# A change to a kernel

A Trainium2 kernel in raw Bass. Each change is traced through the code before it is run; then its result is given, and at the end why.

## The inputs

From the reference program:

~~~python
kernel_name = 'mk_gnn_preln_d4_gnn_r16_3ef119'
~~~

The reference program's inputs, by name, type and shape:

~~~text
x: float32 [6250, 128]
src: int32 [100000]
dst: int32 [100000]
edge_attr_32: float32 [100000, 32]
edge_attr_32_n2: float32 [100000, 32]
edge_attr_64: float32 [100000, 64]
edge_attr_64_n2: float32 [100000, 64]
edge_type_16: int32 [100000]
edge_weight: float32 [100000]
L0_gnn_eps: float32 [1]
L1_gnn_W_node: float32 [128, 128]
L1_gnn_b_node: float32 [128]
L1_gnn_conv_weight: float32 [3, 128, 128]
L1_gnn_w_ih: float32 [384, 128]
L1_gnn_w_hh: float32 [384, 128]
L1_gnn_b_ih: float32 [384]
L1_gnn_b_hh: float32 [384]
L2_gnn_weight: float32 [8, 128, 128]
L2_gnn_comp: float32 [16, 8]
L2_gnn_attn_w1: float32 [320, 128]
L2_gnn_attn_b1: float32 [128]
L2_gnn_attn_w2: float32 [128, 1]
L2_gnn_attn_b2: float32 [1]
L2_gnn_update: float32 [128, 128]
L3_gnn_W: float32 [128, 128]
L3_gnn_b: float32 [128]
~~~

## The kernel

This version passes the check below. Parts that the changes do not touch are left out, as marked.

~~~python
from contextlib import ExitStack, nullcontext
import concourse.bass as bass
from concourse import mybir
ALU = mybir.AluOpType
ACT = mybir.ActivationFunctionType
AX = mybir.AxisListType
F32 = mybir.dt.float32
BF16 = mybir.dt.bfloat16
I32 = mybir.dt.int32
U32 = mybir.dt.uint32
P = 128
D = 128
N = 6250
E = 100000
GN = 4
NG = -(-N // (P * GN))
NT = -(-N // P)
NP = NT * P
BLK = -(-N // P)
PAD_NODE = BLK * P - 1
R, B = 16, 8
LAYERS = 3
DE, DA = 64, 32
NN_FULL = N // P
N_REST = N - NN_FULL * P
BANK = 512
LN_EPS = 1e-5
TB = 112
# ... lines 29 to 34 stand in the diff
RD = 32
NRD = S // RD
RING = 64
FEED = ET // RD
ROW_B, ROW_SLOT, ROW_TILE = 0, 32, 64
QUAD = 4
QA = 16
SC = 7
SW = SC * P
LEAD = 4
MR = 8
SLOTS = 4
GS = 4
W1 = D + 1
EW_P, EW_C = 125, 16
EW_N = E // EW_P
EW_CHUNKS = EW_N // EW_C
EW_PIECE = 4
CNT_PIECES = ((0, 3), (3, 5), (5, 7))
KC_PIECE = 8
PB = 8
PLACES = ET // PB
CH = 4
KC = P // CH
HB = BLK + 1
C_MAX = (TB * P + (CH - 1) * BLK) // CH
T3_TB, T3_NB = 99, 8
T3 = T3_TB * T3_NB
S3 = T3 + BLK - 1
FULL3 = S3 // RD
ASIDE = T3 * KC
B4 = 4
HALF = NRD // 2
CHUNKS = NB * KC
PASS_L0, PASS_L1, PASS_L2, PASS_L3 = 0, 1, 1 + LAYERS, 2 + LAYERS
PASS_PLACE = PASS_L1
PASS_ORDER = {PASS_L1 + 1: (0, 4), PASS_L1 + 2: (4, NB)}
SORT_AT = 1
PLACE_AT = 1
KEY3_AT, LIST3_AT, LAST_AHEAD = 8, 14, 22
XT, XC = 3 * GN, 4
LN0, N0, G0, G1, G2, N2, N3 = range(7)
SCT = {G0: 0, G1: 4, G2: 14}
def tile_at(step):
    t = step * 2 * TB // (HALF * RD)
    return t if (step + 1) * 2 * TB // (HALF * RD) > t else None
def gnn_kernel(nc, a, out):
    assert S == NRD * RD and BLK + 8 <= RING <= BLK + RD and RING & RING - 1 == 0
    assert NB * C_MAX <= ASIDE and C_MAX <= P * KC and T3 * KC + NB * P * KC < 1 << 17
    assert NRD % 2 == 0 and T3_TB <= P
    with ExitStack() as ctx:
        def sb(name, shape, dt=F32):
            return ctx.enter_context(nc.sbuf_tensor(name, shape, dt))
        def sem(name):
            return ctx.enter_context(nc.semaphore(name))
        def dram(name, shape, dt=F32):
            return nc.dram_tensor(name, shape, dt, kind="Internal").ap()
        h_rows = dram("h_rows", (NP, D))
        t_rows = dram("t_rows", (BLK * P * R, D))
        tab_i = dram("tab_i", (ET, 3 * P), I32)
        tab_d = dram("tab_d", (ET, 2 * P), I32)
        ew_flat = dram("ew_flat", (EP,))
        q_flat = dram("q_flat", (ET * BLK,))
        by_src = dram("by_src", (ASIDE + NB * P * KC, CH))
        ps = ctx.enter_context(nc.psum_tensor("ps", [P, 8, BANK], F32))
        two = ps[:, :, :].rearrange("p (k b) c -> p k (b c)", b=2)
        irow = sb("irow", [P, P])
# ... lines 102 to 105 left out
        before = sb("before", [P, P])
# ... lines 107 to 140 left out
        G = sb("G", [P, RING, W1])
        M = sb("M", [P, MR, P])
        Gs = sb("Gs", [P, GS, D])
        g_flat = G[:, :, :].rearrange("p u c -> p (u c)")
        cst = g_flat[0:2, 0:3 * P].bitcast(I32).rearrange("p (k c) -> p k c", k=3)
        rel = sb("rel", [P, S])
        ix_src = sb("ix_src", [P, T3], U32)
        w_l = sb("w_l", [P, S3])
        b_i = sb("b_i", [P, S], I32)
        rl = sb("rl", [P, ET], BF16)
# ... lines 151 to 170 left out
        src_f = gate[:, 3 * NB * P:3 * NB * P + ET]
        hs_eq = gate[0:TB, NB * P:NB * P + NB * P // 2].bitcast(BF16).rearrange("p (b c) -> p b c", b=NB)
        hs_t = sb("hs_t", [P, S3])
        pk = sb("pk", [P, ET])
        pos = sb("pos", [P, ET], I32)
        ix_t = pos[:].bitcast(U32)
# ... lines 177 to 198 left out
        hi_f = gate[:, 0:ET]
        lo_i = gate[:, ET:2 * ET].bitcast(I32)
        lo_f = hs_t[:, 0:ET]
        hi_m = sorting[:, 0:2 * B4 * P].rearrange("p (q k c) -> p q k c", q=2, k=B4)
        lo_m = sorting[:, 2 * B4 * P:4 * B4 * P].rearrange("p (q k c) -> p q k c", q=2, k=B4)
        above = gate[:, ET:ET + KC * HB].rearrange("p (k h) -> p k h", k=KC)
        cix_f = sb("cix_f", [P, KC])
        rel3 = hs_t
        ix_d = ix_src
# ... lines 208 to 215 left out
        conv_raw = big[:, 0:LAYERS * D].rearrange("p (l d) -> p l d", l=LAYERS)
# ... lines 217 to 219 left out
        convT = big[:, 10 * D:13 * D].rearrange("p (l d) -> p l d", l=LAYERS)
# ... lines 221 to 232 left out
        wc = sb("wc", [P, LAYERS, 3 * D])
# ... lines 234 to 251 left out
        a_l = pk
        by_rel = sorting[:, 0:4 * QA * R].rearrange("p (k s r) -> p k s r", k=4, r=R)
        rows3 = sorting[0:T3_TB, 4 * QA * R:4 * QA * R + T3_NB * P].rearrange("p (b c) -> p b c", b=T3_NB)
        ix3_i = gate[:, 0:T3].bitcast(I32)
# ... lines 256 to 298 left out
        s_zero = sem("s_zero")
        s_zact = sem("s_zact")
        s_att = sem("s_att")
        s_eg = sem("s_eg")
        s_eix = sem("s_eix")
        s_m = sem("s_m")
        s_g = [sem(f"s_g{u}") for u in range(RD)]
        s_mm = sem("s_mm")
        s_gs = sem("s_gs")
        s_add = sem("s_add")
        s_hold = [sem(f"s_hold{k}") for k in range(3)]
        s_var = sem("s_var")
        s_rs = sem("s_rs")
        s_ln = sem("s_ln")
        s_hg = sem("s_hg")
        s_hst = sem("s_hst")
        s_hs = [sem("s_hs0"), sem("s_hs1")]
        s_a1 = sem("s_a1")
        s_a2 = sem("s_a2")
        s_a3 = sem("s_a3")
        s_a4 = sem("s_a4")
        s_a5 = sem("s_a5")
        s_a6 = sem("s_a6")
        s_a7 = sem("s_a7")
        s_a8 = sem("s_a8")
        s_a9 = sem("s_a9")
        s_a10 = sem("s_a10")
        s_te = [sem("s_te0"), sem("s_te1")]
        s_ts = [sem("s_ts0"), sem("s_ts1")]
        s_tm = sem("s_tm")
        s_aw = sem("s_aw")
        s_arr = [sem(f"s_arr{k}") for k in range(3 + LAYERS)]
        per = {
            "ln": (1, 1, 0, 0, 1, 1, 0),
            "a1": (0, 1, 0, 0, 0, 0, 1),
            "a3": (0, 1, 3, 3, 3, 1, 1),
            "a4": (0, 1, 3, 3, 3, 0, 0),
            "a5": (0, 1, 1, 1, 1, 0, 0),
            "a6": (0, 1, 1, 1, 0, 0, 1),
            "a7": (0, 0, 0, 0, 1, 1, 0),
            "a8": (0, 0, 2, 2, 2, 0, 1),
            "a2": (0, 1, 0, 0, 0, 1, 1),
            "a10": (0, 1, 1, 1, 1, 0, 0),
            "a9": (0, 0, 0, 0, 1, 0, 0),
            "hst": (1, 0, 0, 0, 1, 1, 0),
        }
        def b(name, phase):
            return 1 + NG * sum(per[name][:phase])
        def stores(phase):
            return b("hst", phase)
        def unrolled(stages):
            deep = max(lag for lag, _ in stages)
            for s in range(NG + deep):
                for lag, step in stages:
                    if 0 <= s - lag < NG:
                        step(s - lag)
        def rounds(eng, r0, r1):
            return nullcontext(r0) if r1 == r0 + 1 else eng.Fori(r0, r1)
        def tiles(g):
            return NT - (NG - 1) * GN if isinstance(g, int) and g == NG - 1 else GN
        def group(t, g):
            return t[:, bass.ds(g * GN, tiles(g)), :]
        def feat(g):
            return HT[:, bass.ds(g * GN * P, tiles(g) * P)]
        def sums(g):
            return sumT[:, g * GN * P:(g * GN + tiles(g)) * P]
# ... lines 365 to 371 stand in the diff
            return 16 * (TWO_STORES[phase] * ((NG + 1 - q) // 2) + (done + 1 - q) // 2)
        def bank(k, g):
            return ps[:, k, 0:tiles(g) * P]
        def table_parts(i, c0, c1):
            for c in range(c0, c1):
                t = i * GN + c // 4
                if t < BLK:
                    yield t, c % 4
        Z_AT, N_AT = {G0: 2, G1: 2, G2: 3}, {G0: 3, G1: 3, G2: 2}
        PARTS = ((0, 4), (4, 10), (10, 16))
        L1_PASSES = range(PASS_L1, PASS_L1 + LAYERS)
        N_LOADS = 25
        TABLES_D, TABLES_I = 6, 8
        LN0_FIRST = XT // GN
        block = ctx.enter_context(nc.Block())
        rows_of = h_rows.rearrange("(t p) d -> p t d", p=P)
        def tile_table(eng, to, name, done):
            eng.dma_start(to[0:FULL, :], a[name][0:FULL * P].rearrange("(t c) -> t c", c=P)).then_inc(done, 16)
            eng.dma_start(to[FULL:FULL + 1, 0:REST],
                          a[name][FULL * P:E].rearrange("(t c) -> t c", t=1)).then_inc(done, 16)
        @block.sync
        def _(sp):
            for s in (s_hst, *s_ts):
                sp.sem_inc(s, 16)
            sp.wait_ge(s_pad, 1)
            for k in range(XC - 1):
                at = slice(k * XT, (k + 1) * XT)
                sp.dma_start(X[:, at, :], a["x"][k * XT * P:(k + 1) * XT * P].rearrange("(t p) d -> p t d", p=P)) \
                    .then_inc(s_x[k], 16)
            at = (XC - 1) * XT
            sp.dma_start(X[:, at:NN_FULL, :], a["x"][at * P:NN_FULL * P].rearrange("(t p) d -> p t d", p=P)) \
                .then_inc(s_x[XC - 1], 16)
            sp.dma_start(X[0:N_REST, NN_FULL, :], a["x"][NN_FULL * P:N]).then_inc(s_x[XC - 1], 16)
            sp.dma_start(eps_c[:], a["L0_gnn_eps"].rearrange("(a o) -> a o", a=1).broadcast_to((P, 1))).then_inc(s_eps, 16)
            for k, name in enumerate(("dst", "src", "edge_type_16")):
                tile_table(sp, tab_i[:, k * P:(k + 1) * P], name, s_tabi)
            sp.dma_start(tab_i[FULL:FULL + 1, :].rearrange("t (k c) -> t k c", k=3)[:, :, REST:P],
                         cst[0:1, :, 0:P - REST]).then_inc(s_tabi, 16)
            sp.dma_start(tab_i[FULL + 1:ET, :], cst[:, :, :].rearrange("t k c -> t (k c)")).then_inc(s_tabi, 16)
            sp.dma_start(ew_flat[E:EP].rearrange("(p c) -> p c", p=11), zf[0:11, 0:32]).then_inc(s_ews, 16)
            sp.dma_start(by_src[0:ASIDE].rearrange("c k -> (c k)").rearrange("(p k c) -> p k c", p=P, c=T3_TB),
                         zf[:, 0:T3_TB].rearrange("p (k c) -> p k c", k=1).broadcast_to((P, T3_NB, T3_TB))) \
                .then_inc(s_zd, 16)
            sp.wait_ge(s_tabi, 16 * TABLES_I)
            for k in range(2):
                sp.dma_start(rows_i[:, k], tab_i[:, k * P:(k + 1) * P].rearrange("(b p) c -> p b c", p=TB)) \
                    .then_inc(s_rows, 16)
            def h_store(phase, src, ready, at):
                def one(i):
                    sp.wait_ge(ready, i + at + 1)
                    sp.dma_start(rows_of[:, bass.ds(i * GN, tiles(i)), :], src(i)).then_inc(s_hst, 16)
                with sp.Fori(0, NG - 1) as i:
                    one(i)
                one(NG - 1)
# ... lines 426 to 432 stand in the diff
                with sp.Fori(0, FEED) as r:
# ... lines 434 to 450 stand in the diff
                    for t in range(i * GN + 2 * h, min(BLK, i * GN + 2 * h + 2)):
                        for e in range(2):
                            sp.wait_ge(s_te[e], 1 + 2 * (t + 1))
                        sp.dma_start(t_out[:, t, :], t_buf[t % 2]).then_inc(s_ts[t % 2], 16)
                return step
            def rows_out(i):
                sp.wait_ge(s_hg, b("ln", G2) + i + 1)
                sp.dma_start(group(rows_of, i), HG[:, 0:tiles(i), :]).then_inc(s_hst, 16)
            unrolled([(4, table_out(0)), (2, rows_out), (4, table_out(1))])
            for q in range(4):
                sp.wait_ge(s_sct[q], 16 * (CHUNKS // 4))
# ... lines 462 to 468 stand in the diff
                sp.dma_start(out_of[:, i * GN:(i + 1) * GN, :], HS2[i % 2][:, :, :]).then_inc(s_hs[i % 2], 16)
            sp.wait_ge(s_a6, b("a6", N3) + NG)
            sp.dma_start(out[NN_FULL * P:N], HS2[(NG - 1) % 2][0:N_REST, NN_FULL - (NG - 1) * GN, :]) \
                .then_inc(s_hs[(NG - 1) % 2], 16)
            for q in range(2):
                sp.wait_ge(s_hs[q], two_stores(q, N3))
        @block.gpsimd
        def _(pool):
            for s in (s_rs, s_ln):
                pool.sem_inc(s, 1)
            nc.gpsimd.iota(irow[:], [[1, P]], base=0, channel_multiplier=0,
                           allow_small_or_imprecise_dtypes=True)
            nc.gpsimd.iota(icol[:], [[0, 1]], base=0, channel_multiplier=1,
                           allow_small_or_imprecise_dtypes=True)
            nc.gpsimd.iota(tcol[:], [[TB, NB]], base=0, channel_multiplier=1,
                           allow_small_or_imprecise_dtypes=True)
            nc.gpsimd.iota(srow[:], [[1, SW]], base=0, channel_multiplier=0,
                           allow_small_or_imprecise_dtypes=True).then_inc(s_iota, 1)
            nc.gpsimd.iota(ccol[:], [[1, KC]], base=0, channel_multiplier=KC,
                           allow_small_or_imprecise_dtypes=True)
            nc.gpsimd.iota(aside[:], [[P * KC, NB]], base=ASIDE, channel_multiplier=0,
                           allow_small_or_imprecise_dtypes=True)
            nc.gpsimd.iota(tcol3[:], [[T3_TB, T3_NB]], base=0, channel_multiplier=1,
                           allow_small_or_imprecise_dtypes=True)
            nc.gpsimd.iota(thr3[:], [[KC * T3_TB, T3_NB]], base=KC - 1, channel_multiplier=KC,
                           allow_small_or_imprecise_dtypes=True).then_inc(s_iota, 1)
            def gather(to, table, ix):
                return nc.gpsimd.indirect_dma_start(to, None, table, bass.IndirectOffsetOnAxis(ap=ix, axis=0))
            def gather_pass(k, t0, t1, table, ix):
                for t in range(t0, t1):
                    if t % 4 == 0 and t >= RD:
                        pool.wait_ge(s_arr[k], t + 4 - RD)
                    if t % 4 == 0 and t + 3 >= RING:
                        if k in L1_PASSES:
                            pool.wait_ge(s_gs, (k - PASS_L1) * S + t + 3 - RING + BLK)
                        else:
                            pool.wait_ge(s_mm, k * S + t + 3 - RING + BLK)
                    gather(G[:, t % RING, 0:D], table, ix[:, t:t + 1]).then_inc(s_g[t % RD], 16)
            def deviation(phase, i):
                at = slice(i * GN, i * GN + tiles(i))
                pool.wait_ge(s_var, b("ln", phase) + i + 1)
                nc.gpsimd.tensor_tensor(rstd[:, at], var_e[:, at], mhalf[:, 0:tiles(i)], ALU.pow).then_inc(s_rs, 1)
                pool.wait_ge(s_rs, b("ln", phase) + i + 1)
                nc.gpsimd.tensor_tensor(nbias[:, at], nmean[:, at], rstd[:, at], ALU.mult).then_inc(s_ln, 1)
            placed = [0]
            def scatter(n):
                for c in range(placed[0], min(CHUNKS, placed[0] + n)):
                    v, k = divmod(c, KC)
                    nc.gpsimd.indirect_dma_start(
                        by_src, bass.IndirectOffsetOnAxis(ap=cix[:, c:c + 1], axis=0),
                        chunks[:, v, k * CH:(k + 1) * CH], None).then_inc(s_sct[c % 4], 16)
                placed[0] = min(CHUNKS, placed[0] + n)
            for i in range(LN0_FIRST):
                deviation(LN0, i)
            pool.wait_ge(s_tix, 1)
            pool.wait_ge(s_tabd, 16 * TABLES_D)
            for i in range(NG):
                if i < SC:
                    gather(T_i[:, i, :], tab_d, tix[:, i:i + 1]).then_inc(s_tg[0], 16)
                if i >= LN0_FIRST:
                    deviation(LN0, i)
            pool.wait_ge(s_ix, 1)
# ... lines 531 to 537 stand in the diff
                deviation(N0, i)
                if i < SC:
                    gather(E_w[:, i, :], ew_flat.rearrange("(t c) -> t c", c=P), tix[:, i:i + 1]).then_inc(s_tg[1], 16)
            for l in range(LAYERS):
# ... lines 542 to 548 stand in the diff
                    pool.wait_ge(s_cix, done)
                    pool.wait_ge(s_part, 2 + done)
                for i in range(NG):
                    if per["ln"][ph]:
                        deviation(ph, i)
                    scatter(SCT[ph])
            pool.wait_ge(s_hst, 16 * b("hst", N2))
            pool.wait_ge(s_eix, 1)
            for c in range(2):
                gather(erps[:, c * D:(c + 1) * D], h_rows, eix_u[:, c:c + 1]).then_inc(s_eg, 16)
            scatter(CHUNKS)
            for q in range(2):
                pool.wait_ge(s_ts[q], 16 * (1 + (BLK + 1 - q) // 2))
            pool.wait_ge(s_ix, 2)
            gather_pass(PASS_L2, 0, LIST3_AT * RD - RD, t_rows, ix_t)
            pool.wait_ge(s_tix, 2)
            for q in range(4):
                pool.wait_ge(s_sct[q], 16 * (CHUNKS // 4))
# ... lines 567 to 573 stand in the diff
                nc.gpsimd.memset(HTA[:, lo:hi], 0.0).then_inc(s_zero, 1)
            unrolled([(0, lambda i: deviation(N2, i)), (2, clean3)])
            pool.wait_ge(s_ix, 3)
            pool.wait_ge(s_hst, 16 * stores(N3))
            gather_pass(PASS_L3, 0, T3, h_rows, ix_d)
        @block.tensor
        def _(pe):
            units = [0]
            def unit():
                units[0] += 1
                pe.wait_ge(s_rdy, units[0])
            def mm(dst, lhsT, rhs, start=True, stop=True):
                return nc.tensor.matmul(dst, lhsT, rhs, start=start, stop=stop, skip_group_check=True)
            def one_round(k, r, n, extra=None, steps=RD):
                lists = b_i if k != PASS_L3 else b3_i
                _, at_g = nc.values_load_multi_w_load_instructions(
                    lists[ROW_SLOT:ROW_SLOT + 1, bass.ds(r * RD, steps)], engines=[mybir.EngineType.PE],
                    min_val=0, max_val=RING - 1,
                    skip_runtime_bounds_check_because="a slot is a tile's number modulo RING")
                _, upto = nc.values_load_multi_w_load_instructions(
                    lists[ROW_TILE:ROW_TILE + 1, bass.ds(r * (RD // QUAD), steps // QUAD)],
                    engines=[mybir.EngineType.PE], min_val=1, max_val=T3)
                for u in range(steps):
                    s = r * RD + u
                    if u % QUAD == 0:
                        pe.wait_ge(s_arr[k], upto[u // QUAD])
                    pe.wait_ge(s_add, k * S + s + 1)
                    pe.wait_ge(s_m, k * S + s + 1)
                    rows_u = G[:, bass.ds(at_g[u], 1), 0:n].rearrange("p t d -> p (t d)")
                    mm(ps[:, u % SLOTS, 0:n], M[:, u % MR, :], rows_u).then_inc(s_mm, 1)
                    if extra:
                        extra(r, u)
            def round_by_feature(k, r, extra=None):
                for u in range(RD):
                    s = r * RD + u
                    pe.wait_ge(s_add, k * S + s + 1)
                    pe.wait_ge(s_m, k * S + s + 1)
                    pe.wait_ge(s_gs, (k - PASS_L1) * S + s + 1)
                    mm(ps[:, u % SLOTS, 0:P], Gs[:, u % GS, :], M[:, u % MR, :]).then_inc(s_mm, 1)
                    if extra:
                        extra(r, u)
            def pass_by_feature(k, r0, r1, extra=None):
                with rounds(pe, r0, min(r1, FEED)) as r:
                    round_by_feature(k, r, extra)
                for r in range(max(r0, FEED), r1):
                    round_by_feature(k, r, extra)
            def gather_pass(k, r0, r1, n, extra=None):
                with rounds(pe, r0, min(r1, FEED)) as r:
                    one_round(k, r, n, extra)
                for r in range(max(r0, FEED), r1):
                    one_round(k, r, n, extra)
            def added(steps):
                pe.wait_ge(s_add, SLOTS + steps)
            def staircase(k0, k1, tb, nb, steps):
                unit()
                for c in range(SC):
                    for t in range(nb):
                        mm(ps[:, k1, c:c + 1], cmp[0:tb, t, c * P:(c + 1) * P], ones_b[0:tb, 0:1],
                           start=t == 0, stop=t == nb - 1)
                for t in range(nb):
                    mm(two[:, k0, 0:BANK], ones_b[0:tb, :], cmp[0:tb, t, 0:BANK], start=t == 0, stop=t == nb - 1)
                    last = mm(two[:, k0, BANK:steps], ones_b[0:tb, :], cmp[0:tb, t, BANK:steps],
                              start=t == 0, stop=t == nb - 1)
                last.then_inc(s_tr, 1)
            def by_step(k, of):
                for c in range(SC):
                    last = nc.tensor.transpose(two[:, k, c * P:(c + 1) * P], of(c), ident[:])
                return last
            def by_edge(k, tiles):
                unit()
                for t in range(NB):
                    at = t * TB if t < 4 else BANK + (t - 4) * TB
                    last = nc.tensor.transpose(two[:, k, at:at + TB], tiles[:, t, :], ident[0:TB, 0:TB])
                last.then_inc(s_tr, 1)
            def turn(i, dst, src, done):
                for j in range(tiles(i)):
# ... lines 650 to 653 left out
            for s in (s_a1, s_a3, s_a5, s_a9, s_pm):
                pe.sem_inc(s, 1)
# ... lines 656 to 661 left out
            gather_pass(PASS_L0, 0, SORT_AT, D)
# ... lines 663 to 666 left out
            for l in range(LAYERS):
# ... lines 668 to 672 left out
            for l in range(LAYERS):
                last = mm(ps[:, 4 + l, 0:3 * D], convT[:, l, :], ihT)
            last.then_inc(s_tr, 1)
            gather_pass(PASS_L0, SORT_AT, NRD, D)
            added((PASS_L0 + 1) * S)
# ... lines 678 to 711 left out
            def place(r, u):
                v = u // PB
                j = (r - PLACE_AT) * (RD // PB) + v
                if u % PB == 3 and not (isinstance(j, int) and j >= PLACES):
                    pe.wait_ge(s_oh, j + 1)
                    mm(ps[:, 4 + v % 2, 0:PB * BLK], before_b[:], oh[:, v % 2, :]).then_inc(s_rk, 1)
            def order(i, rr, u):
# ... lines 719 to 722 left out
                if isinstance(i, int) and 2 * i + part >= NB:
# ... lines 724 to 737 left out
            for l in range(LAYERS):
                pe.wait_ge(s_a10, b("a10", G0 + l))
                k = PASS_L1 + l
# ... lines 741 to 743 left out
                elif k == PASS_L1 + 1:
# ... lines 745 to 764 left out
                def gru_back(i):
                    pe.wait_ge(s_a8, b("a8", ph) + 2 * i + 2)
                    if l < LAYERS - 1:
# ... lines 768 to 788 left out
                if l < LAYERS - 1:
# ... lines 790 to 804 left out
            gather_pass(PASS_L2, 0, KEY3_AT, W1)
# ... lines 806 to 811 left out
            gather_pass(PASS_L2, KEY3_AT, LIST3_AT, W1)
# ... lines 813 to 818 left out
            gather_pass(PASS_L2, LIST3_AT, NRD, W1)
            added((PASS_L2 + 1) * S)
            def n2_mm(i):
                if i >= 2:
                    pe.wait_ge(s_a2, b("a2", N2) + i - 1)
                for j in range(tiles(i)):
                    last = mm(ps[:, i % 2, j * D:(j + 1) * D], HT[:, bass.ds((i * GN + j) * P, P)], upd[:])
# ... lines 826 to 828 left out
            gather_pass(PASS_L3, 0, FULL3, W1)
            one_round(PASS_L3, FULL3, W1, steps=S3 - FULL3 * RD)
            added(PASS_L3 * S + S3)
# ... lines 832 to 836 left out
            def n3_mm(i):
# ... lines 838 to 840 left out
                for j in range(tiles(i)):
# ... lines 842 to 845 left out
        def _(dve):
# ... lines 847 to 873 left out
            for s in (s_var, s_a6, s_a7, s_a8, s_te[1]):
                dve.sem_inc(s, 1)
            dve.sem_inc(s_add, SLOTS)
# ... lines 877 to 890 left out
            def steps_of(key, tb, nb, steps, k0, k1, to_b, to_bb, tau, beside=None):
# ... lines 892 to 904 left out
                link(V.tensor_single_scalar(to_b[at, :], to_b[at, :], RING - 1, ALU.bitwise_and))
# ... lines 906 to 909 left out
            def norm_step(ph, i):
                norm.turn(i, 2)
                dve.sem_inc(s_hold[1], 1)
                for j in range(tiles(i)):
                    ins = V.bn_stats(bst[:, j, :], X[:, bass.ds(i * GN + j, 1), :].rearrange("p t d -> p (t d)"))
                norm(ins)
                dve.sem_inc(s_hold[1], 1)
                for j in range(tiles(i)):
                    ins = V.bn_aggr(mv[:, j, :], bst[:, j, :])
                norm(ins)
                V.tensor_scalar(var_e[:, bass.ds(i * GN, tiles(i))], mv[:, 0:tiles(i), 1], LN_EPS, None, ALU.add)
                V.tensor_scalar(nmean[:, bass.ds(i * GN, tiles(i))], mv[:, 0:tiles(i), 0], -1.0, None, ALU.mult) \
# ... lines 922 to 942 left out
            V.tensor_copy(ix_src[:, 0:4 * TB], two[:, 2, 0:4 * TB])
            link(V.tensor_copy(ix_src[:, 4 * TB:ET], two[:, 2, BANK:BANK + ET - 4 * TB]))
# ... lines 945 to 960 left out
            def build(k, slot, s, of, weight):
                at = of[:, bass.ds(s, 1)]
                if weight is None:
                    ins = V.tensor_scalar(M[:, slot, :], irow[:], at, None, ALU.is_equal)
                else:
                    ins = V.tensor_scalar(M[:, slot, :], irow[:], at, weight[:, bass.ds(s, 1)],
# ... lines 967 to 971 left out
            def one_round(k, r, ahead, acc, n, of, weight, blocks, extra=None, steps=RD):
                _, at_b = nc.values_load_multi_w_load_instructions(
                    blocks[0:1, bass.ds(r * RD, steps)], engines=[mybir.EngineType.DVE],
                    min_val=0, max_val=BLK - 1,
                    skip_runtime_bounds_check_because="a block of the staircase lies in 0 to BLK - 1 by its construction")
                for u in range(steps):
# ... lines 978 to 982 left out
                    to = acc[:, bass.ds(at_b[u], 1), 0:n].rearrange("p t d -> p (t d)")
# ... lines 984 to 986 left out
            def gather_pass(k, r0, r1, acc, n, of, weight, blocks, extra=None):
                with rounds(dve, r0, min(r1, FEED)) as r:
                    one_round(k, r, RD, acc, n, of, weight, blocks, extra)
                for r in range(max(r0, FEED), r1):
                    one_round(k, r, RD if r < NRD - 1 else RD - LEAD, acc, n, of, weight, blocks, extra)
            def ew_chunk(c, q, turn):
# ... lines 993 to 998 left out
                V.tensor_copy(ew_t[:, bass.ds(c * EW_C, EW_C)], ew_r[:]).then_inc(s_ewc, 1)
            def weigh_and_count(r, u):
# ... lines 1001 to 1005 left out
                if u % 16 == 11:
                    h = i * 2 + u // 16
                    for b0, b1 in CNT_PIECES:
                        ins = V.tensor_scalar(hs_eq[:, b0:b1, :], hs_row[:, b0:b1, :], srow[0:TB, bass.ds(h, 1)],
                                              None, ALU.is_equal)
                    link(ins)
                    for b0, b1 in CNT_PIECES:
                        V.tensor_reduce(cnt[:, bass.ds(h, 1), b0:b1].rearrange("p h b -> p (h b)"),
                                        hs_eq[:, b0:b1, :], AX.X, ALU.add)
            lead_in(PASS_L0, rel, w_l)
            gather_pass(PASS_L0, 0, SORT_AT, X, D, rel, w_l, b_i)
            def from_pair(to, k):
                V.tensor_copy(to[:, 0:4 * TB], two[:, k, 0:4 * TB])
                return V.tensor_copy(to[:, 4 * TB:ET], two[:, k, BANK:BANK + ET - 4 * TB])
# ... lines 1020 to 1038 left out
            V.tensor_copy(convT, ps[:, 4, 0:3 * D].rearrange("p (l d) -> p l d", l=LAYERS))
# ... lines 1040 to 1043 left out
            V.tensor_copy(wc[:], ps[:, 4:4 + LAYERS, 0:3 * D])
# ... lines 1045 to 1047 left out
            gather_pass(PASS_L0, SORT_AT, NRD, X, D, rel, w_l, b_i, weigh_and_count)
            link.leave(NRD - SORT_AT, 6)
            signal(s_cnt)
            dve.wait_ge(s_add, SLOTS + (PASS_L0 + 1) * S)
# ... lines 1052 to 1108 left out
            def one_hots(j, v):
                hs = hs_t[:, bass.ds(j * PB, PB)].rearrange("p (k c) -> p k c", c=1).broadcast_to((P, PB, BLK))
# ... lines 1111 to 1113 left out
            def place(r, u):
# ... lines 1115 to 1119 left out
                if isinstance(j, int) and j >= PLACES:
# ... lines 1121 to 1123 left out
                if u % PB == 6:
# ... lines 1125 to 1132 left out
                    V.tensor_copy(pos[:, bass.ds(j * PB, PB)], pos_f[:]).then_inc(s_pos, 1)
            def places(j, q):
                row = irow[:].rearrange("p (k c) -> p k c", k=1).broadcast_to((P, 2, P))
                for t, to, done in ((hi_f, hi_m, s_hi), (lo_f, lo_m, s_lo)):
                    for k in range(0, B4, 2):
                        ins = V.tensor_tensor(to[:, q, k:k + 2], row, lanes(t[:, bass.ds(j * B4 + k, 2)], P, P),
                                              ALU.is_equal)
                    ins.then_inc(done, 1)
            def chunk_places(v):
                def over(t):
                    return t[:, bass.ds(v, 1), :].broadcast_to((P, KC_PIECE, HB))
# ... lines 1144 to 1151 left out
                V.tensor_tensor(cix[:, bass.ds(v * KC, KC)], cix_f[:], ccol[:], ALU.add).then_inc(s_cix, 1)
# ... lines 1153 to 1162 left out
            for l in range(LAYERS):
                k = PASS_L1 + l
                if k == PASS_L1 + 1:
# ... lines 1166 to 1172 left out
                if k in PASS_ORDER:
# ... lines 1174 to 1176 left out
                    if k == PASS_L1 + 1:
# ... lines 1178 to 1180 left out
                if k == PASS_PLACE:
                    gather_pass(k, 0, PLACE_AT, *args)
                    gather_pass(k, PLACE_AT, NRD, *args, place)
                    link.part(NRD - 1 - PLACE_AT, 8, 4)
                else:
                    def order_and_relation(r, u, k=k):
                        order(PASS_ORDER[k][0] // 2 + r // HALF, r % HALF, u, PASS_ORDER[k][1] * (TB // B4))
                        if k == PASS_L1 + 2:
                            relation(r, u)
                            if r == FEED and u == 0:
                                link(V.tensor_copy(src_f, ix_src[:, 0:ET]))
                                link(V.scalar_tensor_tensor(ix_t, src_f, float(R), rl[:], ALU.mult, ALU.add))
# ... lines 1193 to 1203 left out
                def gru_h(i):
                    dve.wait_ge(s_a4, b("a4", ph) + 3 * i + 3)
                    dve.wait_ge(s_a5, b("a5", ph) + i)
                    if l < LAYERS - 1:
# ... lines 1208 to 1213 left out
                def gru_x(i):
# ... lines 1215 to 1217 left out
                    V.sem_inc(s_a7, 1)
# ... lines 1219 to 1227 left out
                if l < LAYERS - 1:
# ... lines 1229 to 1251 left out
            def attention(q, to):
                at = bass.ds(q * QA, QA)
# ... lines 1254 to 1257 left out
                V.tensor_reduce(a_l[:, at], by_rel[:, to], AX.X, ALU.add).then_inc(s_aw, 1)
# ... lines 1259 to 1270 left out
            V.memset(G[:, :, D:W1], 1.0)
            lead_in(PASS_L2, rel, None)
            dve.wait_ge(s_zero, 1 + NG * LAYERS)
            args = (HNA, W1, rel, None, b_i)
            gather_pass(PASS_L2, 0, KEY3_AT, *args, attention_ahead(0))
# ... lines 1276 to 1292 left out
            gather_pass(PASS_L2, KEY3_AT, LIST3_AT, *args, attention_ahead(KEY3_AT))
            link.leave(LIST3_AT - KEY3_AT, 4)
# ... lines 1295 to 1304 left out
            link(V.tensor_copy(ix3_i[:, 5 * T3_TB:T3], two[:, 3, BANK:BANK + 3 * T3_TB]))
# ... lines 1306 to 1308 left out
            gather_pass(PASS_L2, LIST3_AT, LAST_AHEAD, *args, attention_ahead(LIST3_AT))
            link.leave(LAST_AHEAD - LIST3_AT, 4)
            def last_attention(r, u):
                if u == 8 and 2 * (r + 2) < ET // QA:
                    attention(2 * (r + 2), 0)
            for r in range(LAST_AHEAD, NRD):
                one_round(PASS_L2, r, RD if r < NRD - 1 else RD - LEAD, *args, last_attention)
            link.leave(1, link.k)
            dve.wait_ge(s_add, SLOTS + (PASS_L2 + 1) * S)
            def n2_x(i):
                first.turn(i, 2)
                dve.wait_ge(s_a2, b("a2", N2) + i + 1)
                to = N2S[i % 2][:, 0:tiles(i), :]
                first(V.tensor_tensor(to, to, group(HNA, i)[:, :, 0:D], ALU.add))
                first(V.scalar_tensor_tensor(xg(i), of(flat(N2S[i % 2]), i), 0.0, xg(i), ALU.max, ALU.add))
                V.sem_inc(s_a7, 1)
# ... lines 1325 to 1328 left out
            lead_in(PASS_L3, rel3, None)
            dve.wait_ge(s_zero, 1 + NG * (LAYERS + 1))
            with dve.Fori(0, FULL3) as r:
                one_round(PASS_L3, r, RD, acc3, W1, rel3, None, b3_i)
            one_round(PASS_L3, FULL3, S3 - FULL3 * RD - LEAD, acc3, W1, rel3, None, b3_i, steps=S3 - FULL3 * RD)
            dve.wait_ge(s_add, SLOTS + PASS_L3 * S + S3)
            link(V.tensor_scalar(inv_s[:], acc3[:, :, D], 1.0, None, ALU.max))
            link(V.reciprocal(inv_s[:], inv_s[:]))
            def n3_y(i):
                if i >= 2:
                    dve.wait_ge(s_a1, b("a1", N3) + i - 1)
                for j in range(tiles(i)):
                    at = bass.ds(i * GN + j, 1)
# ... lines 1342 to 1345 left out
            def n3_out(i):
# ... lines 1347 to 1350 left out
                for j in range(tiles(i)):
# ... lines 1352 to 1356 left out
        def _(act):
            A = nc.scalar
            def hold(s, value):
                act.wait_ge(s, value)
                act.sem_inc(s_hold[2], 1)
            for s in (s_hg, s_a2, s_a4, s_a10, s_te[0]):
                act.sem_inc(s, 1)
            act.sem_inc(s_part, 2)
# ... lines 1365 to 1375 left out
            act.dma_start(tab_d[FULL + 1:ET, :], cst[:, 1:3, :].rearrange("t k c -> t (k c)")).then_inc(s_tabd, 16)
            def normalise(ph, dst, free=None):
                def step(i):
# ... lines 1379 to 1381 left out
                    for j in range(tiles(i)):
                        ins = A.activation(dst(i, j), X[:, bass.ds(i * GN + j, 1), :].rearrange("p t d -> p (t d)"),
                                           ACT.Relu, bias=nbias[:, bass.ds(i * GN + j, 1)],
                                           scale=rstd[:, bass.ds(i * GN + j, 1)])
                    ins.then_inc(s_hg, 1)
                return step
            def into_hn(i, j):
                return HN[:, bass.ds(i * GN + j, 1), :].rearrange("p t d -> p (t d)")
# ... lines 1390 to 1420 left out
            def ew_load(c, q):
                at = bass.ds(c * EW_C, EW_C)
# ... lines 1423 to 1430 left out
            A.copy(HNA[:], zeros.broadcast_to((P, NT, W1))).then_inc(s_zero, 1)
# ... lines 1432 to 1436 left out
            act.dma_start(ew_flat[0:E].rearrange("(p c) -> p c", p=EW_P), ew_t).then_inc(s_ews, 16)
            def copy_in(ph):
                def step(i):
                    act.wait_ge(s_a1, b("a1", ph) + i + 1)
                    if ph in (N0, N3):
                        if i >= 2:
                            act.wait_ge(s_a3, b("a3", ph) + i - 1)
                        A.copy(of(aT2[i % 2], i), bank(4 + 2 * (i % 2), i)).then_inc(s_a2, 1)
# ... lines 1445 to 1452 left out
            def n0_relu(i):
                act.wait_ge(s_a5, b("a5", N0) + i)
                hold(s_a3, b("a3", N0) + i + 1)
                A.activation(of(dS, i), bank(i % 2, i), ACT.Relu, bias=b_node[:]).then_inc(s_a4, 1)
                A.activation(feat(i), bank(i % 2, i), ACT.Relu, bias=b_node[:]).then_inc(s_a10, 1)
            unrolled([(0, normalise(N0, into_hg2, hg_free)), (1, copy_in(N0)), (2, n0_relu)])
            def by_step(k, beside):
                for r in range(NRD):
                    _, at_g = nc.values_load_multi_w_load_instructions(
                        b_i[ROW_SLOT:ROW_SLOT + 1, r * RD:(r + 1) * RD], engines=[mybir.EngineType.Activation],
                        min_val=0, max_val=RING - 1,
                        skip_runtime_bounds_check_because="a slot is a tile's number modulo RING")
                    _, upto = nc.values_load_multi_w_load_instructions(
                        b_i[ROW_TILE:ROW_TILE + 1, r * (RD // QUAD):(r + 1) * (RD // QUAD)],
                        engines=[mybir.EngineType.Activation], min_val=1, max_val=T3)
                    for u in range(RD):
                        s = r * RD + u
                        if u % QUAD == 0:
                            act.wait_ge(s_arr[k], upto[u // QUAD])
                        act.wait_ge(s_mm, k * S + s + 1 - GS)
                        A.copy(Gs[:, u % GS, :],
                               G[:, bass.ds(at_g[u], 1), 0:D].rearrange("p t d -> p (t d)")).then_inc(s_gs, 1)
# ... lines 1475 to 1485 left out
            def number(j):
                act.wait_ge(s_lo, j + 1)
                for k in range(B4):
                    to = lo_m[:, j % 2, k, :]
                    ins = A.mul(to, to, pk[:, j * B4 + k:j * B4 + k + 1])
                ins.then_inc(s_low, 1)
            def ordered(v):
                act.wait_ge(s_pm, 1 + (v + 1) * (TB // B4))
                A.copy(chunks[:, v, :], ps[:, 6 + v % 2, 0:P]).then_inc(s_part, 1)
            def order(v0, v1, r, u):
                t = tile_at(r % HALF * RD + u)
                if t is None:
                    return
                v = v0 + r // HALF * 2 + t // TB
                j = v * (TB // B4) + t % TB // B4
                if v < v1 and t % B4 == B4 - 1 and j + 1 < v1 * (TB // B4):
                    number(j + 1)
                if v0 < v < v1 and t % TB == 5:
                    ordered(v - 1)
            for l in range(LAYERS):
                ph = G0 + l
                if PASS_L1 + l == PASS_PLACE:
                    act.wait_ge(s_qrdy, 1)
                    act.dma_start(q_flat.rearrange("(b p h) -> p b h", p=TB, h=BLK), Q).then_inc(s_qst, 16)
                    by_step(PASS_L1 + l, spread)
                else:
                    v0, v1 = PASS_ORDER[PASS_L1 + l]
                    number(v0 * (TB // B4))
                    by_step(PASS_L1 + l, lambda r, u, v0=v0, v1=v1: order(v0, v1, r, u))
                    ordered(v1 - 1)
                def clean(i):
                    act.wait_ge(s_a3, b("a3", ph) + 3 * i + 3)
                    A.copy(sums(i), zf[:, 0:1].broadcast_to((P, tiles(i) * P))).then_inc(s_zero, 1)
                def gate_r(i):
                    act.wait_ge(s_a3, b("a3", ph) + 3 * i + 1)
                    if i >= 1:
                        act.wait_ge(s_a8, b("a8", ph) + 2 * i - 1)
                    A.activation(of(rS, i), bank(0, i), ACT.Sigmoid, bias=b_rz[:, 0:1]).then_inc(s_a4, 1)
                def gate_z(i):
                    act.wait_ge(s_a3, b("a3", ph) + 3 * i + Z_AT[ph])
                    if i >= 1:
                        act.wait_ge(s_a8, b("a8", ph) + 2 * i)
                    A.activation(of(zS, i), bank(1, i), ACT.Sigmoid, bias=b_rz[:, 1:2]).then_inc(s_a4, 1)
                def gate_n(i):
                    act.wait_ge(s_a8, b("a8", ph) + 2 * i + 1)
                    A.activation(of(nS, i), of(tS, i), ACT.Tanh, bias=b_ih[:, 2:3]).then_inc(s_a4, 1)
                def keep(i):
                    hold(s_a8, b("a8", ph) + 2 * i + 2)
                    A.copy(feat(i), of(dS, i)).then_inc(s_a10, 1)
                def hg_used(i):
                    if not (isinstance(i, int) and i == 0):
                        act.wait_ge(s_a9, b("a9", G2) + i)
                    act.wait_ge(s_hst, 16 * (stores(G2) + i))
                def next_copy(i):
                    hold(s_a9, b("a9", G2) + i + 1)
                    A.copy(feat(i), bank(5, i)).then_inc(s_a10, 1)
                def table_odd(part):
                    def step(i):
                        for t, c in table_parts(i, *PARTS[part]):
                            if c % 2 == 1:
                                act.wait_ge(s_tm, 4 * t + c + 1)
                                act.wait_ge(s_ts[t % 2], 16 * (1 + t // 2))
                                A.copy(t_buf[t % 2][:, c * BANK:(c + 1) * BANK], ps[:, 7, :]).then_inc(s_te[0], 1)
                    return step
                if l < LAYERS - 1:
                    unrolled([(0, gate_r), (1, keep), (0, gate_z), (0, clean), (0, gate_n)])
                else:
                    unrolled([(4, table_odd(0)), (0, gate_r), (0, gate_z), (0, gate_n), (0, clean), (4, table_odd(1)),
                              (2, normalise(G2, into_hg, hg_used)), (3, next_copy), (4, table_odd(2))])
            act.wait_ge(s_att, 1)
# ... lines 1556 to 1561 stand in the diff
                    A.mul(G[:, u, 0:D], G[:, u, 0:D], a_l[:, bass.ds(i * RING + u, 1)]).then_inc(s_arr[PASS_L2], 1)
            with act.Fori(0, ET // RING) as i:
                attend(i, RING)
            attend(ET // RING, ET % RING)
            def n2_out(i):
                act.wait_ge(s_a3, b("a3", N2) + i + 1)
                if i >= 2:
                    act.wait_ge(s_a7, b("a7", N2) + i - 1)
                for j in range(tiles(i)):
                    ins = A.mul(N2S[i % 2][:, j, :], ps[:, i % 2, j * D:(j + 1) * D],
                                HNA[:, bass.ds(i * GN + j, 1), D:W1].rearrange("p t d -> p (t d)"))
                ins.then_inc(s_a2, 1)
            unrolled([(0, n2_out), (2, normalise(N2, into_hn))])
            unrolled([(0, copy_in(N3))])
_INS = ["x", "src", "dst", "edge_attr_32", "edge_attr_32_n2", "edge_attr_64", "edge_attr_64_n2",
        "edge_type_16", "edge_weight", "L0_gnn_eps", "L1_gnn_W_node", "L1_gnn_b_node",
        "L1_gnn_conv_weight", "L1_gnn_w_ih", "L1_gnn_w_hh", "L1_gnn_b_ih", "L1_gnn_b_hh",
        "L2_gnn_weight", "L2_gnn_comp", "L2_gnn_attn_w1", "L2_gnn_attn_b1", "L2_gnn_attn_w2",
        "L2_gnn_attn_b2", "L2_gnn_update", "L3_gnn_W", "L3_gnn_b"]
def kernel(**inputs):
    import numpy as _np
    import concourse.bacc as _bacc
    from concourse import mybir as _mybir
    from concourse.bass_utils import run_bass_kernel_spmd as _run
    nc = _bacc.Bacc("TRN2", target_bir_lowering=False, num_devices=1)
    arrays, aps = {}, {}
    for name in _INS:
        v = _np.ascontiguousarray(inputs[name])
        arrays[f"in_{name}"] = v
        aps[name] = nc.dram_tensor(f"in_{name}", v.shape, _mybir.dt.from_np(v.dtype), kind="ExternalInput").ap()
    out = nc.dram_tensor("out_x", (N, D), F32, kind="ExternalOutput").ap()
    gnn_kernel(nc, aps, out)
    r = _run(nc, [arrays], core_ids=[0])
    return r.results[0]["out_x"]
~~~

## The check

Each version is built for the chip and then run in the instruction-level simulator with its race detector on. The run must end, and the outputs must be finite and agree with the reference within bounds. A version can fail by a data race, a semaphore race, a deadlock, NaN or inf, wrong values, a read of memory that it has not written, or a refusal by the build. The simulator fills memory that was never written with NaN and refuses most reads of bytes that still belong to an earlier tile. The race detector takes semaphore waits and drains, with what follows from them, as order. Queue order serves between TensorE's matmuls and transposes, except in the row-tile case below; on another engine it does not order a compute instruction's write after an earlier compute instruction's read, whatever the distance. It also counts as data races, when nothing orders them, two engines on one PSUM bank and 32-partition quadrant, reads included; two matmuls from different row tiles of one tiling mode into one bank and quadrant; and two Pool instructions in which different Q7 cores both read or both write the same 16 partitions, the cores being counted from each operand's start partition. A wait on an engine's compute instruction covers its earlier compute instructions. Most reads of SBUF or PSUM bytes last written under another tensor's name are refused, padding included.

## Change 1, to the kernel above

~~~diff
--- before.py
+++ after.py
@@ -29,6 +29,7 @@
 NB = 7
 ET = TB * NB
 EP = ET * P
+EF = -(-E // P)
 FULL = E // P
 REST = E - FULL * P
 S = ET + BLK - 1
@@ -365,7 +366,7 @@
         def of(t, g):
             return t[:, 0:tiles(g) * P]
         def uses(u):
-            return -(-(ET - u) // RD)
+            return -(-(EF - u) // RD)
         TWO_STORES = {N0: 0, G0: 1, G1: 2, N3: 3}
         def two_stores(q, phase, done=None):
             done = NG if done is None else done
@@ -426,7 +427,7 @@
             h_store(LN0, lambda i: group(HN, i), s_hg, b("ln", LN0))
             sp.wait_ge(s_list, 1)
             sp.dma_start(rl_i, tab_i[:, 2 * P:3 * P].rearrange("(b p) c -> p b c", p=TB)).then_inc(s_rows, 16)
-            def arrivals(k, tiles):
+            def arrivals(k, tiles, fetched):
                 def one(r, u):
                     sp.wait_ge(s_g[u], 16 * (k * uses(u) + r + 1))
                     sp.sem_inc(s_arr[k], 1)
@@ -434,17 +435,20 @@
                     for u in range(RD):
                         one(r, u)
                 for u in range(tiles - FEED * RD):
-                    one(FEED, u)
-            arrivals(PASS_L0, ET)
+                    if FEED * RD + u < fetched:
+                        one(FEED, u)
+                    else:
+                        sp.sem_inc(s_arr[k], 1)
+            arrivals(PASS_L0, ET, EF)
             for i in range(NG):
                 sp.wait_ge(s_a6, b("a6", N0) + i + 1)
                 sp.dma_start(group(rows_of, i), HS2[i % 2][:, 0:tiles(i), :]).then_inc(s_hs[i % 2], 16)
             for l in range(LAYERS - 1):
-                arrivals(PASS_L1 + l, ET)
+                arrivals(PASS_L1 + l, ET, EF)
                 for i in range(NG):
                     sp.wait_ge(s_a6, b("a6", G0 + l) + i + 1)
                     sp.dma_start(group(rows_of, i), HSG[i % 2][:, 0:tiles(i), :]).then_inc(s_hs[i % 2], 16)
-            arrivals(PASS_L1 + LAYERS - 1, ET)
+            arrivals(PASS_L1 + LAYERS - 1, ET, EF)
             t_out = t_rows.rearrange("(t p r) d -> p t (r d)", p=P, r=R)
             def table_out(h):
                 def step(i):
@@ -462,7 +466,7 @@
             sp.dma_start(rows3, by_src[0:ASIDE].rearrange("(b p c) k -> p b (c k)", b=T3_NB, p=T3_TB)) \
                 .then_inc(s_rows3, 16)
             h_store(N2, lambda i: group(HN, i), s_hg, b("ln", N2))
-            arrivals(PASS_L3, T3)
+            arrivals(PASS_L3, T3, T3)
             out_of = out[0:NN_FULL * P].rearrange("(t p) d -> p t d", p=P)
             for i in range(NG - 1):
                 sp.wait_ge(s_a6, b("a6", N3) + i + 1)
@@ -531,7 +535,7 @@
             pool.wait_ge(s_hst, 16 * stores(N0))
             gather_pass(PASS_L0, 0, RD // 2, h_rows, ix_src)
             pool.wait_ge(s_list, 1)
-            gather_pass(PASS_L0, RD // 2, ET, h_rows, ix_src)
+            gather_pass(PASS_L0, RD // 2, EF, h_rows, ix_src)
             pool.wait_ge(s_ews, 32)
             pool.wait_ge(s_cnt, 1)
             for i in range(NG):
@@ -542,7 +546,7 @@
                 ph = G0 + l
                 for q in range(2):
                     pool.wait_ge(s_hs[q], two_stores(q, ph - 1))
-                gather_pass(PASS_L1 + l, 0, ET, h_rows, ix_src)
+                gather_pass(PASS_L1 + l, 0, EF, h_rows, ix_src)
                 if PASS_L1 + l in PASS_ORDER:
                     done = PASS_ORDER[PASS_L1 + l][1]
                     pool.wait_ge(s_zd, 16)
@@ -567,7 +571,7 @@
             for c in range(SC):
                 gather(L3_rows[:, c, :], by_src[0:ASIDE].rearrange("(t c) k -> t (c k)", c=KC),
                        tix[:, c:c + 1]).then_inc(s_tg[2], 16)
-            gather_pass(PASS_L2, LIST3_AT * RD - RD, ET, t_rows, ix_t)
+            gather_pass(PASS_L2, LIST3_AT * RD - RD, EF, t_rows, ix_t)
             def clean3(i):
                 lo, hi = i * GN * W1, (i * GN + tiles(i)) * W1
                 pool.wait_ge(s_a3, b("a3", N2) + min(NG, i + 2))
@@ -1556,6 +1560,9 @@
             A.activation(alog[:, 1:2], alog[:, 0:1], ACT.Sigmoid, bias=ab2[:]).then_inc(s_att, 1)
             def attend(i, n):
                 for u in range(n):
+                    if isinstance(i, int) and i * RING + u >= EF:
+                        act.sem_inc(s_arr[PASS_L2], 1)
+                        continue
                     if u % QA == 0:
                         act.wait_ge(s_aw, i * (RING // QA) + u // QA + 1)
                     act.wait_ge(s_g[u % RD], 16 * (PASS_L2 * uses(u % RD) + i * (RING // RD) + u // RD + 1))
~~~

### Trace

1. The hunks, in order.
 - `EF = -(-E // P)` is 782. ET = 112*7 = 784, S = 784+48 = 832, NRD = 26, FEED = 24, FULL = 781, REST = 32.
 - `uses(u)` counts gathers per `s_g[u]` from EF.
 - `arrivals` takes `fetched`. Tiles 782 and 783 bump `s_arr[k]` with no wait on `s_g`.
 - The calls for L0 and the three L1 passes pass EF. The L3 call passes T3 = 792.
 - Pool gathers of L0, L1 and the second part of L2 stop at EF, so slots 14 and 15 of `G` miss one refill.
 - `attend` skips the multiply for tiles 782 and 783 and does `act.sem_inc(s_arr[PASS_L2], 1)`.

2. Counts on `s_g`. For u = 0..13, ceil((782-u)/32) is 25 (u = 13: 769/32 rounds up to 25). For u = 14, 768/32 is 24, and u = 15..31 also give 24. Pool issues tiles 0..781: residue 13 receives 13, 45, ..., 781, which is 25. Residue 14 ends at 750, which is 24. The two agree.

3. Waits in `arrivals`. For L1's first pass (k=1), r=0, u=14 waits 16*(24+1) = 400, which is the 25th gather on that semaphore, tile 14 of this pass. At r=23 it waits 16*48, which is tile 750. In the tail, 784-768 = 16 trips: u = 0..13 satisfy 768+u < 782 and wait at r=24, and u = 14, 15 only increment. The total on `s_arr[k]` stays 784, so PE waits up to 784 are met.

4. L2 and L3. L2 gathers run 0..415, then 416..781, in total EF. `attend` for tile 781 (i=12, u=13) waits 16*(4*25+24+0+1) = 16*125, the fifth pass's 25th gather. L3 at u=14 waits 16*(5*24+r+1) after 120 earlier gathers. Its tail has 24 trips with fetched = 792, so every one waits, and the last ones (u=14..23) need 25 gathers in that pass. Pool issues 792 tiles, which supplies them. No hang arises here.

5. Can a moved count make Pool wait for something that no longer comes? `gather_pass` waits on `s_arr[k]` at t+4-RD; at t=780 that is 752. The ring wait at 780 is 780+3-64+49 = 768 steps. Both lie below the ends 784 and 832. Closed.

6. What do the consumers read for tiles 782 and 783? The slots are 782 % 64 = 14 and 15. Their last writers are tiles 718 and 719 of the same pass, already read under `s_arr` waits. They are written bytes under the name `G`, finite. In L0 that holds too, since a first pass has filled every slot by tile 63. No NaN fill is reached.

7. Do the stale rows reach a real node? Tile 782 starts at edge 100096, past E, so all its edges are padding, filled from `cst`. The name `PAD_NODE` gives node 6271, block 48, row 127, while real nodes end at 6249, row 105. The exact fill of `cst` is left out. With that destination, the one-hot M selects only row 127, and other blocks get zero times a finite number. By feature, `Gs` copies the stale slot and the product lands in column 127. Row 127 was already a dump row, and the last store writes only `HS2[...][0:N_REST` of that block. LayerNorm, the gates and the matmuls are per node, so the garbage stays there. The ones column D is not touched by the gather or by `A.mul`.

8. Is skipping the attention product harmful? Slot 14 keeps tile 718 already multiplied once, so it is finite and goes to the pad node. `s_aw` is waited at u=0 of i=12 (value 49 = 784/16), and u = 14, 15 never carried that wait. Fine.

9. Reuse across passes. The next pass writes slot 14 at t=14 with no ring wait. Pool enters L1 passes only after `s_hs` stores, L2 after `s_ts`, L3 after `s_hst` of stores(N3). These depend on finished accumulations, which depend on the PE steps that read tile 782. In L1 the `Gs` copies precede those steps. Ordered.

10. SP's bare increments follow SP's own wait-then-increment pairs, all on one sequencer. They cannot overtake a gather, since u=13 was waited just before. Closed in program order.

11. ACT's bare increments differ. `A.mul(...).then_inc(s_arr[PASS_L2], 1)` for tile 781 is followed by two `act.sem_inc`. The Trainium skill's PSUM page says a sequencer instruction waits only for earlier ones to be dispatched, so an increment there is no completion signal. Could PE pass early? The last quad of steps (828..831) needs tile 783, `upto` 784, which takes all 782 multiplies plus both increments, so it is safe. The quad before it may wait for about 780, which 778 multiplies plus 2 early increments would meet if several multiplies were still in flight.

12. How likely is that? Each multiply sits behind its own `act.wait_ge(s_g[...])`, and the gathers are issued one by one by Pool, so normally only the multiply of 781 is outstanding when the increments fire. The count then runs past 780 only after tiles 0..780 are done or nearly so. Whether the detector treats increments from one queue as ordered is not shown. The rule that a wait on an engine's compute instruction covers its earlier compute instructions leans toward accepting them. This is the one open risk.

13. Legality: `sem_inc` on ACT is already used, `isinstance(i, int)` guards the loop register, and attend(12, 16) has an integer i. No new memory is used.

14. Weighing. Counts, ring slots and finiteness close, and only the ACT increments beside in-flight multiplies remain, a possible semaphore race on L2's near-last quad. The riskiest new access is the read of slots 14 and 15 for the missing tiles. It closes by tiles 718 and 719 having filled them and by the pad row taking the result. The forecast is a pass, with a semaphore race as the alternative.

Verdict before the run: it passes the check (chance of passing: 60 in 100).

### Result

The version failed with a semaphore race.

~~~text
SemaphoreRace: Activation (I-100747) increments semaphore 221:s_arr4 from 782 to 783 and is not ordered after PE (I-32177)'s wait for it >= 753, which can be met by Activation (I-100595) (incremented it to 753) and also by this update: on hardware the wait may pass after either.
~~~

## Trying a fix

Step 11 found it: ACT's bare `act.sem_inc(s_arr[PASS_L2], 1)` for tile 782 takes `s_arr4` from 782 to 783, ordered neither after PE's wait for 753 nor after tile 752's `A.mul`. ACT must first wait for its multiplies; SP's bare increments already follow waits.

~~~diff
--- before.py
+++ after.py
@@ -1562,4 +1562,5 @@
                 for u in range(n):
                     if isinstance(i, int) and i * RING + u >= EF:
+                        act.wait_ge(s_arr[PASS_L2], i * RING + u)
                         act.sem_inc(s_arr[PASS_L2], 1)
                         continue
~~~

At tile 782 the wait is for 12*64+14 = 782, which exactly the 782 `A.mul` increments supply, so both bare increments follow every count that PE or Pool waits for. At tile 783 the value is 783, given by the increment before it. Neither wait depends on PE, so no cycle arises. What remains is a hidden fault in the reuse of slots 14 and 15, which the pass order appears to close. Chance of passing: 88 in 100.

The patched version passed the check.

The run confirms that waiting for 782 orders the bare increments after all the multiplies; the patched version was not run on a chip. The patch cures the fault. ACT's sequencer now waits for its own multiplies before the bare increments. Two phrases of the forecast are false. "every count that PE or Pool waits for" holds only up to 782, since step 11's 784 includes both bare increments. "Neither wait depends on PE": tile 780's gather waits for 768 steps.

## Why change 1 failed

By the Trainium skill's PSUM page, a semaphore operation on the sequencer waits only until earlier instructions are dispatched. Where each increment is 1, as here, an increment that a wait did not count must be ordered after that wait or after the increments it counted. Before the change each increment came from an `A.mul` and fired in order on completion.

A chip could be harmed (not run). ScalarE's queue depth of 8 makes an early wait an unlikely victim, but one near 780 to 782 could pass before its rows in `G` are scaled.

The trace in hindsight. Steps 11 and 12 reached the place and step 12 dismissed it. Step 11 quoted the dispatch rule correctly. Step 12 then claimed "normally only the multiply of 781 is outstanding". That was assumed from Pool issuing gathers one by one. The `s_g` waits show that rows have arrived. Through Pool's wait at t=780 they prove 752 multiplies, so several later ones may be queued when the increments fire.

Step 12 also leaned on "a wait on an engine's compute instruction covers its earlier compute instructions". A bare `act.sem_inc` is not a wait on an engine's instruction, and no wait for ACT's own last multiplies stood before it. Step 11 looked only at waits near 780 and did not compare step 5's bound of 768 steps with PE's later waits, which that bound leaves open. Step 14 then treated a documented hazard as unlikely timing.

Step 10's result stands: SP's increments in `arrivals` follow its own waits. The patched version gives ACT such a wait. The counts in steps 2 to 5 and 8 recount correctly.

To carry over. When a change replaces an engine instruction's `then_inc` by a bare `sem_inc` on the same semaphore, check whether any wait for a lower value can still be open while earlier instructions are in flight. If so, make the issuing engine wait for its own earlier increments before the bare one, or put the extra count on the last real instruction.
